# A change to a kernel

A Trainium2 kernel in raw Bass. Each change is traced through the code before it is run; then its result is given, and at the end why.

## The inputs

From the reference program:

~~~python
kernel_name = 'mk_metaformer_d2_conv_nchw2048_r4_3d731f'
~~~

The reference program's inputs, by name, type and shape:

~~~text
x: float32 [16, 512, 24, 12]
L0_conv_pe_W: float32 [512, 192]
L0_conv_pe_b: float32 [192]
L0_conv_ln_g: float32 [192]
L0_conv_ln_b: float32 [192]
L0_conv_in_W: float32 [192, 768]
L0_conv_conv_w: float32 [384, 1, 3]
L0_conv_conv_b: float32 [384]
L0_conv_xproj_W: float32 [384, 80]
L0_conv_dt_W: float32 [48, 384]
L0_conv_dt_b: float32 [384]
L0_conv_A_log: float32 [384, 16]
L0_conv_D_param: float32 [384]
L0_conv_out_W: float32 [384, 512]
L0_ffn_gate_up_proj: float32 [4, 512, 1024]
L0_ffn_down_proj: float32 [4, 512, 512]
L1_conv_pe_W: float32 [512, 192]
L1_conv_pe_b: float32 [192]
L1_conv_ln_g: float32 [192]
L1_conv_ln_b: float32 [192]
L1_conv_in_W: float32 [192, 768]
L1_conv_conv_w: float32 [384, 1, 3]
L1_conv_conv_b: float32 [384]
L1_conv_xproj_W: float32 [384, 80]
L1_conv_dt_W: float32 [48, 384]
L1_conv_dt_b: float32 [384]
L1_conv_A_log: float32 [384, 16]
L1_conv_D_param: float32 [384]
L1_conv_out_W: float32 [384, 512]
L1_ffn_router_gate: float32 [8, 512]
L1_ffn_expert_gate_up: float32 [8, 512, 512]
L1_ffn_expert_down: float32 [8, 256, 512]
~~~

## The kernel

This version passes the check below. Parts that the changes do not touch are left out, as marked.

~~~python
from contextlib import ExitStack
import concourse.bass as bass
import numpy as np
from concourse import mybir
P = 128
B, CH, H, W = 16, 512, 24, 12
S = H * W
T = B * S
KC = CH // P
HID, INNER, NS, RANK = 192, 384, 16, 48
HH = HID // 2
JC = INNER // P
# ... lines 13 to 15 left out
IB = B // 2
ROWT = S // 3
TILES = T // P
HALF = T // 2
E0, I0 = 4, 512
E1, I1 = 8, 256
PIECE = 1024
PE0 = KC * (2 * I0 + CH) // PIECE
PE1 = (KC * 2 * I1 + 2 * CH) // PIECE
NP0, NP1 = E0 * PE0, E1 * PE1
MT = 2 * TILES + E1
TL = TILES // 2
XG = 8
PG = 3
NPG = TL // PG
# ... lines 31 to 36 left out
QN = IB // QI
FN = 288
FC = HALF // E0 // FN
# ... lines 40 to 49 stand in the diff
XNR = 6
RC = 256
ROUND = 1.5 * 2 ** 23
# ... lines 53 to 57 left out
class Beside:
# ... lines 59 to 61 left out
    def upto(self, slot):
        while self.slot is not None and self.slot <= slot:
            self.slot = next(self.parts, None)
# ... lines 65 to 80 stand in the diff
def metaformer(nc, x, c_mat, c_ind, c_up, c_rout, pe_W, vec_hid, in_W, vec_inner, a_log, xproj, dt_W, out_W,
               w_ffn, router, out):
    f32, f32r, i32 = mybir.dt.float32, mybir.dt.float32r, mybir.dt.int32
# ... lines 84 to 86 left out
    stat_dram = nc.dram_tensor("stat_dram", (2, 2, E0, HALF // E0), f32, kind="Internal").ap()
    w0_dram = nc.dram_tensor("w0_dram", (HB, P, 2, PIECE), f32, kind="Internal").ap()
    w1_dram = nc.dram_tensor("w1_dram", (NP1, P, 2, PIECE), f32, kind="Internal").ap()
# ... lines 90 to 92 left out
    place_of = {q: i for i, (_, q, _) in enumerate(places) if q is not None}
    splits = [(slot, q, n, i) for i, (slot, q, n) in enumerate(places) if q is None or q < HB]
    split_of = {q: r for r, (_, q, _, _) in enumerate(splits) if q is not None}
    ctx = ExitStack()
    with ctx:
        def sb(name, shape, dt=f32, life=ctx):
            return life.enter_context(nc.sbuf_tensor("sb_" + name, shape, dt))
# ... lines 100 to 103 left out
        X = sb("X", [P, KC, T])
        mats = sb("mats", [P, 3, P])
        ident, ones, triu = mats[:, 0, :], mats[:, 1, :], mats[:, 2, :]
        ind = sb("ind", [P, PG, 6])
        half_neg = sb("half_neg", [P, TL])
        VE = sb("VE", [P, TL])
        MV = sb("MV", [P, TL, 2])
        ST6 = sb("ST6", [P, 2, PG, 6])
# ... lines 112 to 118 left out
        PS = ctx.enter_context(nc.psum_tensor("ps", [P, 8, 512], f32))
# ... lines 120 to 124 left out
        xnH = sb("xnH", [P, FC, KC, FN], f32r, ffn)
        xnL = sb("xnL", [P, FC, KC, FN], f32r, ffn)
# ... lines 127 to 132 left out
        itH = sb("itH", [P, FC, KC, FN], f32r, ffn)
        itL = sb("itL", [P, FC, KC, FN], f32r, ffn)
        sg = sb("sg", [P, FC, FN], f32, ffn)
# ... lines 136 to 187 left out
        dx = sb("dx", [P, JC, TT])
        ab = sb("ab", [P, JC, TT])
        delta, du, yy = acc, dx, ab
# ... lines 191 to 198 stand in the diff
        xtok = sb("xtok", [P, XR, CH], f32, patch)
        RI = sb("RI", [P, RRING, PG, RW], f32, patch)
        patch.close()
# ... lines 202 to 235 left out
        ptok_ready, ptok_T, p_ready, tok_ready = sem("ptok_ready"), sem("ptok_T"), sem("p_ready"), sem("tok_ready")
# ... lines 237 to 247 left out
        up_ready, up_added = sem("up_ready"), sem("up_added")
        lt_ready, lst_done, lmv_done, lve_ready, lrs_ready = (
            sem("lt_ready"), sem("lst_done"), sem("lmv_done"), sem("lve_ready"), sem("lrs_ready"))
        mr_ready, mrT, statT_ready, stats_out = sem("mr_ready"), sem("mrT"), sem("statT_ready"), sem("stats_out")
# ... lines 252 to 258 left out
        sg_ready, mul_done, it_hi, it_ready, dn_added = (
            sem("sg_ready"), sem("mul_done"), sem("it_hi"), sem("it_ready"), sem("dn_added"))
# ... lines 261 to 277 left out
        def tile_of(h, t):
            return slice(h * HALF + t * P, h * HALF + (t + 1) * P)
        def image_of(h, b):
            return slice((h * IB + b) * S, (h * IB + b + 1) * S)
# ... lines 282 to 289 stand in the diff
            return 16 * sum(1 for _, _, _, k in splits if k % RING == i % RING and k <= i)
        def loads(i):
            return 16 * sum(1 for k in range(i % RING, i + 1, RING) if places[k][1] is not None and places[k][1] >= HB)
        def place_free(eng, i):
            if i >= RING:
                _, q, n = places[i - RING]
                if q is not None:
                    eng.wait_ge(used, block_used(q))
                if q is None or q < HB:
                    eng.wait_ge(ring_stored[i % RING], stores(i - RING))
        def patch_buffers(c):
            if c == 1:
                return 0, 2, 3, xtok_b, RI_b, ptok_b
            return 4, 6, 7, xtok, RI, ptok
        block = ctx.enter_context(nc.Block())
        @block.sync
        def _(sp):
            sp.dma_start(mats[:, :, :], c_mat).then_inc(consts, 16)
            sp.wait_ge(ind_zero, 1)
            for o in range(PG):
# ... lines 310 to 312 left out
            def load_images(h):
                for b in range(h * IB, (h + 1) * IB):
                    sp.dma_start(X[:, :, b * S:(b + 1) * S], x[b].rearrange("(k p) s -> p k s", p=P))\
# ... lines 316 to 321 left out
            def load_raw(r):
                _, q, n, _ = splits[r]
                dst = raw[:, r % 2, :]
                if q is None:
                    sp.dma_start(dst, w_ffn[NP0 + n]).then_inc(raw_loaded[r % 2], 16)
                    return
                first_piece, b = q // PE0 % E0 * PE0, q % PE0
                if b < KC:
                    src = w_ffn[first_piece:first_piece + KC].rearrange("k p (u m n) -> m u p k n", u=2, m=KC)
                    to = dst.rearrange("p (k u n) -> p k u n", k=KC, u=2)
                    for u in range(2):
                        sp.dma_start(to[:, :, u, :], src[b, u]).then_inc(raw_loaded[r % 2], 16)
                else:
                    src = w_ffn[first_piece + KC:first_piece + PE0].rearrange("n p (r h c) -> h n p r c", r=2, h=2)
                    to = dst.rearrange("p (n r c) -> p n r c", n=2, r=2)
                    for n in range(2):
                        sp.dma_start(to[:, n, :, :], src[b - KC, n]).then_inc(raw_loaded[r % 2], 16)
            def raw_pieces():
                for r, (slot, q, n, i) in enumerate(splits):
# ... lines 341 to 344 left out
                    to = w1_dram[n] if q is None else w0_dram[q]
                    sp.dma_start(to, ring[:, i % RING, :, :].bitcast(f32)).then_inc(ring_stored[i % RING], 16)
            def second_layer():
                yield FFN - 12
                sp.wait_ge(up_added, 2 * 2 * IB)
# ... lines 350 to 357 left out
            def first_expert():
                yield 2 * FFN - 7
                sp.wait_ge(lo_done, len(splits))
                sp.wait_ge(used, 2 * FFN - (USES - 2 * PAIRS))
# ... lines 362 to 409 left out
        def _(pool):
            def patch(l, h, at, rate=1):
                c = 2 * l + h
                for g in range(NPG):
                    yield at + int((3 * g + 3) * rate)
                    pool.wait_ge(ve_ready, c * NPG + g + 1)
                    pool.tensor_tensor(pRS[:, g * PG:(g + 1) * PG], pVE[:, g * PG:(g + 1) * PG], half_neg[:, 0:PG],
                                       ALU.pow).then_inc(rs_ready, 1)
            def mixer(l, h, at, pace):
# ... lines 419 to 421 left out
                pool.tensor_tensor(rsh[:, :], veh[:, :], half_neg[0:TT, 0:1], ALU.pow).then_inc(rsh_ready, 1)
                for j in range(JC):
# ... lines 424 to 427 left out
                    else:
                        pool.wait_ge(scanned, c * JC + j)
# ... lines 430 to 442 stand in the diff
                for r, (slot, q, n, i) in enumerate(splits):
                    yield slot
                    pool.wait_ge(hi_done, r + 1)
                    to = ring[:, i % RING, :, :]
                    pool.tensor_tensor(to[:, 1, :], raw[:, r % 2, :], to[:, 0, :].bitcast(f32), ALU.subtract)\
                        .then_inc(lo_done, 1)
            def gather(i):
                h, m, r = i // NM, i % NM, i % XSR
                if m == 0:
                    pool.wait_ge(source_ready, h + 1)
                    for g in range(XNR // LG):
                        pool.wait_ge(xn_stored[g], 16 * (h + 1) * NLG // (XNR // LG))
                if i == 0:
                    pool.wait_ge(rm_free, 2 * E0 * FC)
                    pool.wait_ge(xn_ready, 2 * E0 * FC)
# ... lines 458 to 469 left out
            beside = [Beside(part) for part in (
                low_parts(), patch(0, 0, FIRST), mixer(0, 0, FIRST + 29, 1), patch(0, 1, FIRST + 27, 0.7), mixer(0, 1, 0, PACE),
                patch(1, 0, FFN, 0.8), mixer(1, 0, FFN + 23, 1))]
            for s in range(FIRST, 2 * FFN):
# ... lines 474 to 495 left out
        def _(pe):
            def three(out_ap, w, xh, xl, start, stop):
                pe.matmul(out_ap, w[0], xh, start=start, stop=False)
                pe.matmul(out_ap, w[1], xh, start=False, stop=False)
                return pe.matmul(out_ap, w[0], xl, start=False, stop=stop)
            def patch(l, h, at, rate=1):
                c = 2 * l + h
                tb, pb, qb, xt, ri, pk = patch_buffers(c)
                for t in range(TL + LAG):
                    yield at + int(t * rate)
# ... lines 506 to 512 stand in the diff
                        if l == 0:
                            pe.wait_ge(x_loaded[(h * HALF + (t + 1) * P - 1) // (S * B // XG)], 16 * (B // XG))
                        if t >= 2:
                            pe.wait_ge(xtok_ready, c * TL + t - 1)
                        for k in range(KC):
                            last = pe.transpose(PS[:, tb + t % 2, k * P:(k + 1) * P], X[:, k, tile_of(h, t)], ident)
                        last.then_inc(tp_ready, 1)
                    if t >= LAG:
                        i = t - LAG
                        if i % PG == 0:
                            pe.wait_ge(ri_ready, c * NPG + i // PG + 1)
                        cut = TT - 6 - 3 * (P * i // ROWT)
                        pe.matmul(PS[0:TT, pb, :], ri[:, i // PG % RRING, i % PG, cut:cut + TT], xt[:, i % XR, :],
# ... lines 526 to 528 left out
                for k in range(KC):
                    last = pe.transpose(PS[:, qb, k * TT:(k + 1) * TT], pk[:, k * P:(k + 1) * P], ident[0:TT, 0:TT])
                last.then_inc(ptok_T, 1)
            def mixer(l, h, at, pace):
# ... lines 533 to 539 stand in the diff
                    last = pe.matmul(PS[0:TT, 4, 0:HID], pT[:, h, k, :], peW[:, k, :], start=k == 0, stop=k == KC - 1)
                last.then_inc(tok_ready, 1)
                yield step(4)
                pe.wait_ge(tk_ready, c + 1)
                for i in range(2):
                    last = pe.transpose(PS[0:HH, 5, i * TT:(i + 1) * TT], tk[:, i * HH:(i + 1) * HH],
                                        ident[0:TT, 0:TT])
# ... lines 547 to 580 left out
                for j in range(JC):
                    yield step(28 + j // 2)
                    if j == 0:
                        pe.wait_ge(out_loaded, 16 * (c + 1))
                        pe.wait_ge(y_ready, c + 1)
                        pe.wait_ge(z_ready, c + 1)
# ... lines 587 to 597 stand in the diff
                        for k in (2 * i, 2 * i + 1):
# ... lines 599 to 618 stand in the diff
                        pe.wait_ge(rw_ready, 1)
                        pe.wait_ge(up_added, (c + 1) * 2 * IB)
                    if t >= 2:
                        pe.wait_ge(lt_free, h * TL + t - 1)
                        pe.wait_ge(logits_ready, h * TL + t - 1)
                    for k in range(KC):
                        cut = k % 2 * RC
                        last = pe.matmul(PS[:, 4 + 2 * (t % 2) + k // 2, cut:cut + P + E1], X[:, k, tile_of(h, t)],
                                         eyeR[:, k, :], start=True, stop=True)
                    last.then_inc(lt_ready, 1)
# ... lines 629 to 640 left out
            def weight(q, k, u):
                at = (2 * k + u) * P
                place = place_of[q] % RING
                return ring[:, place, 0, at:at + P], ring[:, place, 1, at:at + P]
            def block_ready(q):
                if q < HB:
# ... lines 647 to 654 stand in the diff
                    pe.wait_ge(p_ready, 2)
                if m == 0 and u == 0:
# ... lines 657 to 666 stand in the diff
                q = n * PE0 + KC + i
                if c == 0 and u == 0:
                    block_ready(q)
                if i == 0:
                    pe.wait_ge(mul_done if u else sg_ready, n * PAIRS + FC * (KC - 1) + c + 1)
                elif u == 0:
# ... lines 673 to 679 stand in the diff
            pe.wait_ge(consts, 16 + 32 * PG)
            beside = [Beside(part) for part in (
                patch(0, 0, FIRST), mixer(0, 0, FIRST + 29, 1), patch(0, 1, FIRST + 27, 0.7), mixer(0, 1, 0, PACE),
                patch(1, 0, FFN, 0.8), mixer(1, 0, FFN + 23, 1))]
# ... lines 684 to 690 stand in the diff
                for part in beside:
                    part.upto(s)
            for part in beside:
                part.finish()
            def transposes(i):
# ... lines 696 to 698 left out
                else:
                    pe.wait_ge(dn_added, 2 * E0 * 2 * FC)
                for k in range(KC):
                    last = pe.transpose(PS[:, 0, k * P:(k + 1) * P], xs[:, i % XSR, k * P:(k + 1) * P], ident)
# ... lines 703 to 775 left out
        def _(act):
            def patch(l, h, at, rate=1):
# ... lines 778 to 780 left out
                if c == 2:
                    act.wait_ge(up_added, c * 2 * IB)
                if c == 3:
                    act.wait_ge(target_ready, 1)
                    for g in range(XNR // LG):
                        act.wait_ge(xn_stored[g], 16 * NLG // (XNR // LG))
                for t in range(TL):
# ... lines 788 to 791 left out
                    act.activation(xt[:, t % XR, :], PS[:, tb + t % 2, :], ACT.Copy).then_inc(xtok_ready, 1)
                yield at + int(27 * rate)
                act.wait_ge(ptok_T, c + 1)
                act.activation(pT[:, h, :, :], PS[:, qb, 0:KC * TT].rearrange("p (k t) -> p k t", k=KC), ACT.Copy)\
                    .then_inc(p_ready, 1)
            def mixer(l, h, at, pace):
                c, step = 2 * l + h, lambda k: at + int(k * pace)
                yield at - (4 if c == 1 else 12)
                if c:
                    act.wait_ge(up_added, c * 2 * IB)
# ... lines 802 to 808 left out
                act.activation(uu[:, :, :], acc[:, :, :], ACT.Silu).then_inc(u_ready, 1)
# ... lines 810 to 826 left out
                if c == 2:
                    act.wait_ge(wb_ready, 1)
                    act.activation(wbar[:, :], PS[:, 5, 0:E1], ACT.Copy, scale=1.0 / CH).then_inc(wb_sb, 1)
                act.wait_ge(ab_ready, c + 1)
                act.activation(ab[:, :, :], ab[:, :, :], ACT.Exp, scale=-1.0).then_inc(ex_done, 1)
                act.wait_ge(ex_done, 2 * c + 1)
                act.activation(ab[:, :, :], ab[:, :, :], ACT.Ln, bias=1.0).then_inc(ex_done, 1)
                for j in range(JC):
                    for part in range(2):
# ... lines 836 to 842 left out
                        for n in range(part * NS // 2, (part + 1) * NS // 2):
                            last = act.activation(a1[:, j % 2, n, :].rearrange("p (b t) -> p b t", t=L)[:, :, 1:],
                                                  delta[:, j, :].rearrange("p (b t) -> p b t", t=L)[:, :, 1:],
                                                  ACT.Identity, scale=negA[:, j, n:n + 1], bias=1.0)
                    last.then_inc(a1_ready, 1)
                yield step(29)
                act.wait_ge(og_ready, c + 1)
                for q in range(QN):
# ... lines 851 to 865 stand in the diff
                act.dma_start(rout[:, :], c_rout).then_inc(rout_loaded, 16)
                def store(g):
                    act.wait_ge(xnorm, h * TL + (g + 1) * LG)
                    act.dma_start(xn_dram[h][g * LG * P:(g + 1) * LG * P].rearrange("(t p) c -> p t c", p=P),
                                  XN[:, g * LG % XNR:g * LG % XNR + LG, :]).then_inc(xn_stored[g % (XNR // LG)], 16)
                def normalise(g):
                    act.wait_ge(nmr_ready, h * NLG + g + 1)
                    for t in range(g * LG, (g + 1) * LG):
                        act.activation(XN[:, t % XNR, :], XN[:, t % XNR, :], ACT.Identity, scale=RS[:, t:t + 1],
                                       bias=nmr[:, t:t + 1]).then_inc(xnorm, 1)
                for t in range(TL + 6):
                    yield step(40 + t)
                    if t < TL:
                        act.wait_ge(lt_ready, c * TL + t + 1)
                        if t >= XNR and t % LG == 0:
                            g = t // LG
                            act.wait_ge(xn_stored[g % (XNR // LG)], 16 * (h * NLG // (XNR // LG) + g // (XNR // LG)))
                        act.activation(XN[:, t % XNR, :].rearrange("p (b k n) -> p b k n", b=2, k=2),
                                       PS[:, 4 + 2 * (t % 2):6 + 2 * (t % 2), :]
                                       .rearrange("p b (k n) -> p b k n", k=2)[:, :, :, 0:P], ACT.Copy)\
                            .then_inc(lt_free, 1)
                    if t >= 4 and t % LG == 0 and t // LG - 2 < NLG:
                        normalise(t // LG - 2)
                    if t >= 5 and t % LG == 1 and t // LG - 2 < NLG:
# ... lines 890 to 895 left out
                act.activation(scT["tot"][:, :, :], PS[:, 5, 0:TL * E1].rearrange("p (t e) -> p e t", e=E1), ACT.Copy)\
                    .then_inc(r_tot, 1)
            def high_parts():
                for r, (slot, q, n, i) in enumerate(splits):
# ... lines 900 to 902 left out
                    act.activation(ring[:, i % RING, 0, :], raw[:, r % 2, :], ACT.Copy).then_inc(hi_done, 1)
            def blocks_again():
                for q in range(HB, 2 * HB):
                    i, first = place_of[q], place_of[q - HB]
                    yield places[i][0]
                    place_free(act, i)
                    act.wait_ge(ring_stored[first % RING], stores(first))
                    act.dma_start(ring[:, i % RING, :, :].bitcast(f32), w0_dram[q - HB])\
                        .then_inc(w0_loaded[i % RING], 16)
# ... lines 912 to 919 stand in the diff
                              .rearrange("a e n -> e a n").broadcast_to((P, 2, FN))).then_inc(rm_loaded, 16)
            def norm_high(n, c):
                act.wait_ge(xr_ready, n * FC + c + 1)
                if n:
                    act.wait_ge(used, (n - 1) * USES + 2 * FC * (KC - 1) + 2 * c + 2)
                else:
# ... lines 926 to 953 stand in the diff
                if 0 <= s and n + 1 < 2 * E0 and i == 2 * PAIRS - 1:
                    norm_high(n + 1, 0)
                if 0 <= s and n + 1 < 2 * E0 and i == 2 * PAIRS + 4:
                    norm_high(n + 1, 1)
# ... lines 958 to 961 left out
            def x_hi(i):
# ... lines 963 to 965 left out
                act.activation(xtH[:, i % 2, :, :], PS[:, 0, :].rearrange("p (k n) -> p k n", n=P), ACT.Copy)\
                    .then_inc(xt_hi, 1)
            def silu_rows(i):
# ... lines 969 to 971 left out
                act.activation(sgt[:, :], PS[:, 1, 0:512:2], ACT.Silu).then_inc(sgt_ready, 1)
            def h_hi(i):
# ... lines 974 to 976 left out
                act.activation(htH[:, i % 2, :, :], PS[:, 2, 0:2 * P].rearrange("p (k n) -> p k n", n=P), ACT.Copy)\
                    .then_inc(ht_hi, 1)
            def y_copy(i):
# ... lines 980 to 982 left out
                act.activation(ysb[:, i % 2, :], PS[:, 3, :], ACT.Copy).then_inc(y_out, 1)
# ... lines 984 to 1044 left out
        def _(v):
# ... lines 1046 to 1053 left out
            def patch(l, h, at, rate=1):
                c = 2 * l + h
                tb, pb, qb, xt, ri, pk = patch_buffers(c)
                def patch_weights(g):
                    v.wait_ge(rs_ready, c * NPG + g + 1)
                    if g >= RRING:
                        v.wait_ge(pooled, c * TL + (g - RRING + 1) * PG)
                    v.tensor_tensor(ri[:, g % RRING, :, TT - 6:TT],
                                    pRS[:, g * PG:(g + 1) * PG].unsqueeze(2).broadcast_to((P, PG, 6)), ind[:, :, :],
                                    ALU.mult).then_inc(ri_ready, 1)
                yield at
                if c == 0:
                    v.wait_ge(consts, 16 + 32 * PG)
# ... lines 1067 to 1069 left out
                for t in range(TL):
# ... lines 1071 to 1073 left out
                    v.bn_stats(pST6[:, g % 2, t % PG, :], xt[:, t % XR, :]).then_inc(st_done, 1)
                    if t % PG == 0 and g:
                        patch_weights(g - 1)
                    if t % PG == PG - 1:
                        v.wait_ge(st_done, c * TL + t + 1)
                        for i in range(g * PG, t + 1):
                            v.bn_aggr(pMV[:, i, :], pST6[:, g % 2, i % PG, :]).then_inc(mv_done, 1)
# ... lines 1081 to 1092 left out
                v.tensor_scalar(pk[:, :], PS[0:TT, pb, :], mvp[:, 0:1], None, ALU.subtract).then_inc(ptok_ready, 1)
            def mixer(l, h, at, pace):
# ... lines 1095 to 1100 left out
                v.tensor_scalar(veh[:, :], mvh[:, 1:2], 1e-5, None, ALU.add).then_inc(veh_ready, 1)
# ... lines 1102 to 1105 left out
                v.tensor_tensor(tk[:, :], tk[:, :], vhid[:, 2, :], ALU.add).then_inc(tk_ready, 1)
# ... lines 1107 to 1133 left out
                v.tensor_scalar(negA[:, :, :], negA[:, :, :], -1.0, None, ALU.mult).then_inc(na_ready, 1)
# ... lines 1135 to 1139 left out
                v.tensor_tensor(du[:, :, :], delta[:, :, :], uu[:, :, :], ALU.mult).then_inc(du_ready, 1)
# ... lines 1141 to 1151 left out
                for j in range(JC):
# ... lines 1153 to 1161 left out
                    v.tensor_tensor_scan(flat(s), flat(s), flat(db[:, :, :]), 0.0, ALU.mult, ALU.add)\
# ... lines 1163 to 1168 left out
                    v.tensor_tensor(s, s, Bb[:, NS:, :], ALU.mult).then_inc(weighted, 1)
# ... lines 1170 to 1173 left out
                for j in range(JC):
                    link(v.scalar_tensor_tensor(yy[:, j, :], uu[:, j, :], vinn[:, j, 5:6], yy[:, j, :],
                                                ALU.mult, ALU.add))
                v.wait_ge(z_ready, c + 1)
                quad = lambda ap: ap.rearrange("p j (g t) -> p j g t", g=2)
                v.tensor_tensor(yz[:, :, :, 0:QT], quad(yy[:, :, :]), quad(sz[:, :, :]), ALU.mult).then_inc(y_ready, 1)
                yield step(29)
                for q in range(QN):
                    v.wait_ge(gh_ready, c * QN + q + 1)
                    last = v.tensor_tensor(gHL[P // 2:P, q, :], PS[q * P // 2:(q + 1) * P // 2, 7, :],
                                           gHL[0:P // 2, q, :].bitcast(f32), ALU.subtract)
# ... lines 1185 to 1216 stand in the diff
                    g = t // LG
                    v.bn_stats(ST6[:, g % 2, t % LG, :], XN[:, t % XNR, :]).then_inc(lst_done, 1)
                    if t % LG == 0 and g:
                        shift_rows(g - 1)
                    if t % LG == LG - 1:
                        v.wait_ge(lst_done, c * TL + t + 1)
                        for i in range(g * LG, t + 1):
                            v.bn_aggr(MV[:, i, :], ST6[:, g % 2, i % LG, :]).then_inc(lmv_done, 1)
                        v.wait_ge(lmv_done, c * TL + t + 1)
                        v.tensor_scalar(VE[:, g * LG:t + 1], MV[:, g * LG:t + 1, 1], 1e-5, None, ALU.add)\
                            .then_inc(lve_ready, 1)
                for t in range(TL + 1):
                    yield step(40 + t)
                    if t < TL:
                        v.wait_ge(lt_free, h * TL + t + 1)
                        banks = PS[:, 4 + 2 * (t % 2):6 + 2 * (t % 2), :].rearrange("p b (k n) -> p (b k) n", k=2)
                        v.tensor_reduce(logits[:, t, :], banks[:, :, P:P + E1].rearrange("p k e -> p e k"), AX.X,
                                        ALU.add).then_inc(logits_ready, 1)
# ... lines 1235 to 1237 left out
                shift_rows(NLG - 1)
# ... lines 1239 to 1246 left out
                link(v.tensor_tensor(A["log"], logits[:, :, :], by_tile(RS[:, :]), ALU.mult))
                link(v.tensor_reduce(Q["mx"], A["log"], AX.X, ALU.max))
                v.tensor_tensor(A["t"], A["log"], by_tile(Q["mx"]), ALU.subtract).then_inc(rexp_in, 1)
# ... lines 1250 to 1264 left out
                v.tensor_tensor(A["O"], A["oh1"], A["oh2"], ALU.add).then_inc(r_O, 1)
# ... lines 1266 to 1298 left out
                for k in range(2):
                    yield step(67 + 3 * k)
                    if k == 0:
                        for g in range(XNR // LG):
                            v.wait_ge(xn_stored[g], 16 * (h + 1) * NLG // (XNR // LG))
# ... lines 1304 to 1309 left out
                    v.tensor_tensor(oh_m[:, :, :], oh_m[:, :, :].bitcast(f32),
                                    number.unsqueeze(2).broadcast_to((P, TL, NMC)), ALU.mult).then_inc(oh_ready, 1)
# ... lines 1312 to 1319 left out
                link(v.tensor_reduce(F["expert"], less, AX.X, ALU.add))
                link(v.tensor_copy(tile_expert[:, h, :], F["expert"]))
                link(v.tensor_scalar(spare0[:, :], number[:, 0:1], float(2 * HALF - 1), None, ALU.add))
                link(v.tensor_scalar(F["spare"], iM, float(P), spare0[:, 0:1], ALU.mult, ALU.add))
# ... lines 1324 to 1326 left out
                link(v.tensor_tensor(F["number"], F["first"], PS[:, 7, 0:NMC], ALU.add))
                link(v.tensor_scalar(F["above"], F["number"], 0.0, None, ALU.is_gt))
                link(v.tensor_tensor(F["row"], F["number"], F["above"], ALU.subtract))
                v.tensor_copy(source[:, h, :], F["row"]).then_inc(source_ready, 1)
                link(v.tensor_scalar(F["second"], PS[:, 7, 0:NMC], 0.0, float(HALF), ALU.not_equal, ALU.mult))
                link(v.tensor_tensor(F["at"], F["row"], F["second"], ALU.add))
                link(v.tensor_tensor(F["at"], F["at"], F["spare"], ALU.subtract))
                link(v.tensor_tensor(F["at"], F["at"], F["above"], ALU.mult))
                link(v.tensor_tensor(F["at"], F["at"], F["spare"], ALU.add))
                v.tensor_copy(target[:, h, :], F["at"]).then_inc(target_ready, 1)
            def scale(n, c):
                v.wait_ge(rm_loaded, 16 * (n * FC + c + 1))
                v.tensor_tensor(xr[:, :, :], expert_tokens(n, c), rmb[:, 0:1, :].broadcast_to((P, KC, FN)),
                                ALU.mult).then_inc(scaled, 1)
            def shift(n, c):
                v.wait_ge(scaled, n * FC + c + 1)
                v.tensor_tensor(xr[:, :, :], xr[:, :, :], rmb[:, 1:2, :].broadcast_to((P, KC, FN)),
                                ALU.subtract).then_inc(xr_ready, 1)
                v.wait_ge(xr_ready, n * FC + c + 1)
                v.sem_inc(rm_free, 1)
            def norm_low(n, c):
                v.wait_ge(xn_hi, n * FC + c + 1)
                v.tensor_tensor(xnL[:, c, :, :], xr[:, :, :], xnH[:, c, :, :].bitcast(f32), ALU.subtract)\
# ... lines 1350 to 1363 stand in the diff
                v.tensor_tensor(dst, dst, PS[:, 2 * c:2 * c + 2, 0:FN], ALU.add).then_inc(dn_added, 1)
            beside = [Beside(part) for part in (
                patch(0, 0, FIRST), mixer(0, 0, FIRST + 29, 1), patch(0, 1, FIRST + 27, 0.7), mixer(0, 1, 0, PACE),
# ... lines 1367 to 1387 stand in the diff
                    if i == 2 * PAIRS + 2:
                        scale(n + 1, 1)
                    if i == 2 * PAIRS + 3:
                        shift(n + 1, 1)
                    if i == 2 * PAIRS + 5:
                        norm_low(n + 1, 1)
# ... lines 1394 to 1397 left out
            def x_lo(i):
                v.wait_ge(xt_hi, i + 1)
                v.tensor_tensor(xtL[:, i % 2, :, :], PS[:, 0, :].rearrange("p (k n) -> p k n", n=P),
                                xtH[:, i % 2, :, :].bitcast(f32), ALU.subtract).then_inc(xt_ready, 1)
            def hidden(i):
# ... lines 1403 to 1405 left out
                v.tensor_tensor(hh[:, :], sgt[:, :], PS[:, 1, 1:512:2], ALU.mult).then_inc(h_ready, 1)
            def h_lo(i):
                v.wait_ge(ht_hi, i + 1)
                v.tensor_tensor(htL[:, i % 2, :, :], PS[:, 2, 0:2 * P].rearrange("p (k n) -> p k n", n=P),
                                htH[:, i % 2, :, :].bitcast(f32), ALU.subtract).then_inc(ht_ready, 1)
            def combine(h, at):
                for t in range(TL + 2):
                    yield at + 4 * t + 3
                    n = h * TL + t
                    if t < TL:
# ... lines 1416 to 1418 left out
                        v.scalar_tensor_tensor(gt[:, n % 2, :], g12[:, n % GRING, 1, :], score[:, h, 1, t:t + 1],
                                               gs[:, n % 2, :], ALU.mult, ALU.add).then_inc(gt_ready, 1)
                    if t >= 2:
                        v.wait_ge(f_ready, n - 1)
                        dst = X[:, :, tile_of(h, t - 2)]
                        v.tensor_tensor(dst, dst, PS[:, 4 + (n - 2) % 4, :].rearrange("p (k n) -> p k n", n=P),
                                        ALU.add).then_inc(f_added, 1)
# ... lines 1426 to 1470 left out
def kernel(**inputs):
# ... lines 1472 to 1491 left out
    def pieces(a, n):
# ... lines 1493 to 1508 left out
~~~

## The check

Each version is built for the chip and then run in the instruction-level simulator with its race detector on. The run must end, and the outputs must be finite and agree with the reference within bounds. A version can fail by a data race, a semaphore race, a deadlock, NaN or inf, wrong values, a read of memory that it has not written, or a refusal by the build. The simulator fills memory that was never written with NaN and refuses most reads of bytes that still belong to an earlier tile. The race detector takes semaphore waits and drains, with what follows from them, as order. Queue order serves between TensorE's matmuls and transposes, except in the row-tile case below; on another engine it does not order a compute instruction's write after an earlier compute instruction's read, whatever the distance. It also counts as data races, when nothing orders them, two engines on one PSUM bank and 32-partition quadrant, reads included; two matmuls from different row tiles of one tiling mode into one bank and quadrant; and two Pool instructions in which different Q7 cores both read or both write the same 16 partitions, the cores being counted from each operand's start partition. A wait on an engine's compute instruction covers its earlier compute instructions. Most reads of SBUF or PSUM bytes last written under another tensor's name are refused, padding included.

## Change 1, to the kernel above

~~~diff
--- before.py
+++ after.py
@@ -40,10 +40,12 @@
 PAIRS = KC * FC
 USES = 2 * KC * FC + KC * FC
 FFN = E0 * USES
-FIRST = -96
+FIRST = -84
 PACE = 1.15
 LATE = 1.15
 RING = 3
+AHEAD = 3
+TG = TL // FC
 HB = E0 * PE0
 LG = 2
 NLG = TL // LG
@@ -65,16 +67,27 @@
     def finish(self):
         while self.slot is not None:
             self.slot = next(self.parts, None)
+def pair_of(n, i):
+    if n or i >= FC * AHEAD:
+        return i // FC, i % FC
+    return i % AHEAD, i // AHEAD
+def pair_at(n, m, c):
+    return FC * m + c if n or m >= AHEAD else AHEAD * c + m
+def block_used(q):
+    n, m = q // PE0, q % PE0
+    if m < KC:
+        return n * USES + 2 * (pair_at(n, m, FC - 1) + 1)
+    return n * USES + (m + 1) * 2 * FC
 def ring_schedule():
-    blocks = [(4 * q - 7, q, None) for q in range(2 * HB)]
-    pieces = [(-38 + 5 * i, None, i) for i in range(6)]
+    blocks = [((-12, -10, -3)[q] if q < AHEAD else 4 * q - 7, q, None) for q in range(2 * HB)]
+    pieces = [(-44 + 5 * i, None, i) for i in range(6)]
     pieces += [(16 * i + 2, None, 6 + i) for i in range(6)]
     pieces += [(FFN + 6 * i + 2, None, 12 + i) for i in range(12)]
     order = []
     for slot, q, n in sorted(blocks + pieces, key=lambda part: part[0]):
         if len(order) >= RING:
             before = order[-RING]
-            free = before[0] + 5 if before[1] is None else 4 * before[1] + 4
+            free = before[0] + 5 if before[1] is None else block_used(before[1])
             slot = max(slot, free)
         order.append((slot, q, n))
     return order
@@ -191,8 +204,8 @@
         bc = sb("bc", [2 * NS, TT])
         dl = sb("dl", [RANK, TT])
         negA = sb("negA", [P, JC, NS])
-        MR = sb("MR", [P, 2 * TL])
-        statT = sb("statT", [2 * TL, E0, P // E0])
+        MR = sb("MR", [P, FC, 2, TG])
+        statT = sb("statT", [2 * TG, E0, P // E0])
         patch = ExitStack()
         ptok = sb("ptok", [TT, CH], f32, patch)
         patch.close()
@@ -282,8 +295,6 @@
         def expert_tokens(n, c):
             half = X[:, :, n // E0 * HALF:(n // E0 + 1) * HALF].rearrange("p k (t e) -> p k e t", e=E0)
             return half[:, :, n % E0, c * FN:(c + 1) * FN]
-        def block_used(q):
-            return q // PE0 * USES + (q % PE0 + 1) * 2 * FC
         def y_stores(h, r):
             return 16 * (((h + 1) * NM - r + 1) // 2)
         def stores(i):
@@ -430,13 +441,15 @@
                     pool.tensor_tensor(db[:, :, :], du[:, j:j + 1, :].broadcast_to((P, NS, TT)),
                                        Bb[:, 0:NS, :], ALU.mult).then_inc(db_ready, 1)
                 if l == 0:
-                    yield step(54)
-                    pool.wait_ge(lve_ready, h + 1)
-                    pool.tensor_tensor(MR[:, 0:TL], VE[:, :], half_neg[:, :], ALU.pow).then_inc(lrs_ready, 1)
+                    for g in range(FC):
+                        yield step((42, 50)[g])
+                        pool.wait_ge(lve_ready, h * FC + g + 1)
+                        pool.tensor_tensor(MR[:, g, 0, :], VE[:, g * TG:(g + 1) * TG], half_neg[:, 0:TG], ALU.pow)\
+                            .then_inc(lrs_ready, 1)
                 else:
                     for g in range(NLG):
                         yield step(42 + 2 * g)
-                        pool.wait_ge(lve_ready, 2 + h * NLG + g + 1)
+                        pool.wait_ge(lve_ready, 2 * FC + h * NLG + g + 1)
                         pool.tensor_tensor(RS[:, g * LG:(g + 1) * LG], VE[:, g * LG:(g + 1) * LG], half_neg[:, 0:LG],
                                            ALU.pow).then_inc(lrs_ready, 1)
             def low_parts():
@@ -506,7 +519,7 @@
                     if t == 0 and l:
                         pe.wait_ge(dn_added, (h + 1) * E0 * 2 * FC)
                     if t == 0 and c == 2:
-                        pe.wait_ge(statT_ready, 2)
+                        pe.wait_ge(statT_ready, 2 * FC)
                     if t == 0 and c == 3:
                         pe.wait_ge(target_ready, 1)
                     if t < TL:
@@ -533,7 +546,7 @@
                 c, step = 2 * l + h, lambda k: at + int(k * pace)
                 yield step(0)
                 if c == 1:
-                    pe.wait_ge(statT_ready, c)
+                    pe.wait_ge(statT_ready, FC)
                 pe.wait_ge(lw, (l + 1) * 6 * 16)
                 pe.wait_ge(p_ready, c + 1)
                 for k in range(KC):
@@ -587,11 +600,12 @@
                     last = pe.matmul(PS[:, 7, :], yz[:, j, :, :].rearrange("p g t -> p (g t)"), outW[:, j, :],
                                      start=j == 0, stop=j == JC - 1)
                 last.then_inc(og_ready, 1)
-                for b in range(IB):
-                    yield step(31 + b)
+                def upsample(b):
                     if b == 0:
                         pe.wait_ge(up_ready_m, 1)
                         pe.wait_ge(g_ready, c + 1)
+                    if l == 0 and b == IB // FC:
+                        pe.wait_ge(lst_done, c * TL + TG)
                     for i in range(2):
                         if b:
                             pe.wait_ge(up_added, c * 2 * IB + 2 * (b - 1) + i + 1)
@@ -599,20 +613,41 @@
                             last = pe.matmul(PS[:, 4 + k, 0:S], gHL[:, b // QI, k * P:(k + 1) * P], upM[:, b % QI, :],
                                              start=True, stop=True)
                         last.then_inc(up_ready, 1)
+                def tokens_of(q):
+                    if q % TG == 0:
+                        pe.wait_ge(up_added, c * 2 * IB + (q // TG + 1) * 2 * IB // FC)
+                        if q:
+                            pe.wait_ge(statT_ready, h * FC + q // TG)
+                    if q >= 4:
+                        pe.wait_ge(lst_done, c * TL + q - 3)
+                    for k in range(KC):
+                        last = pe.transpose(PS[:, 4 + q % 4, k * P:(k + 1) * P], X[:, k, tile_of(h, q)], ident)
+                    last.then_inc(lt_ready, 1)
+                def rows_of_tiles(g):
+                    pe.wait_ge(mr_ready, h * FC + g + 1)
+                    pe.transpose(PS[0:2 * TG, 6, 3 * P:4 * P], MR[:, g, :, :].rearrange("p a t -> p (a t)"), ident)\
+                        .then_inc(mrT, 1)
                 if l == 0:
-                    for q in range(TL):
-                        yield step(40 + q * 2 // 3)
-                        if q == 0:
-                            pe.wait_ge(up_added, (c + 1) * 2 * IB)
-                        if q >= 4:
-                            pe.wait_ge(lst_done, c * TL + q - 3)
-                        for k in range(KC):
-                            last = pe.transpose(PS[:, 4 + q % 4, k * P:(k + 1) * P], X[:, k, tile_of(h, q)], ident)
-                        last.then_inc(lt_ready, 1)
-                    yield step(57)
-                    pe.wait_ge(mr_ready, h + 1)
-                    pe.transpose(PS[0:2 * TL, 6, 0:P], MR[:, :], ident).then_inc(mrT, 1)
+                    for b in range(IB // FC):
+                        yield step(31 + b)
+                        upsample(b)
+                    for q in range(TG):
+                        yield step(35 + q * 2 // 3)
+                        tokens_of(q)
+                    for b in range(IB // FC, IB):
+                        yield step(38 + b)
+                        upsample(b)
+                    yield step(45)
+                    rows_of_tiles(0)
+                    for q in range(TG, TL):
+                        yield step(46 + (q - TG) // 3)
+                        tokens_of(q)
+                    yield step(53)
+                    rows_of_tiles(1)
                     return
+                for b in range(IB):
+                    yield step(31 + b)
+                    upsample(b)
                 for t in range(TL):
                     yield step(40 + t)
                     if t == 0:
@@ -647,8 +682,9 @@
                     pe.wait_ge(lo_done, split_of[q] + 1)
                 else:
                     pe.wait_ge(w0_loaded[place_of[q] % RING], loads(place_of[q]))
-            def gate_up(n, m, c, u):
-                q, pair = n * PE0 + m, n * PAIRS + FC * m + c
+            def gate_up(n, i, u):
+                m, c = pair_of(n, i)
+                q, pair, bank = n * PE0 + m, n * PAIRS + i, 2 * (i % 2) + u
                 if c == 0 and u == 0:
                     block_ready(q)
                 if q == 0 and c == 0 and u == 0:
@@ -657,10 +693,10 @@
                     pe.wait_ge(xn_ready, n * FC + c + 1)
                     if n:
                         pe.wait_ge(dn_added, n * 2 * FC - FC + c + 1)
-                if m:
-                    pe.wait_ge(mul_done if u else sg_ready, pair - FC + 1)
+                if i >= 2:
+                    pe.wait_ge(mul_done if u else sg_ready, pair - 1)
                 for k in range(KC):
-                    last = three(PS[:, 2 * c + u, 0:FN], weight(q, k, u), xnH[:, c, k, :], xnL[:, c, k, :],
+                    last = three(PS[:, bank, 0:FN], weight(q, k, u), xnH[:, c, k, :], xnL[:, c, k, :],
                                  k == 0, k == KC - 1)
                 last.then_inc(used, 1)
             def down(n, i, c, u):
@@ -673,7 +709,7 @@
                     pe.wait_ge(dn_added, n * 2 * FC + c + 1)
                 for k in range(KC):
                     if i == 0 and u == 0:
-                        pe.wait_ge(it_ready, n * PAIRS + FC * k + c + 1)
+                        pe.wait_ge(it_ready, n * PAIRS + pair_at(n, k, c) + 1)
                     last = three(PS[:, 2 * c + u, 0:FN], weight(q, k, u), itH[:, c, k, :], itL[:, c, k, :],
                                  k == 0, k == KC - 1)
                 last.then_inc(used, 1)
@@ -684,7 +720,7 @@
             for s in range(FIRST, 2 * FFN):
                 n, i = s // USES, s % USES
                 if 0 <= s and i < 2 * PAIRS:
-                    gate_up(n, i // (2 * FC), i // 2 % FC, i % 2)
+                    gate_up(n, i // 2, i % 2)
                 elif 0 <= s:
                     i -= 2 * PAIRS
                     down(n, i // (2 * FC), i // 2 % FC, i % 2)
@@ -851,15 +887,19 @@
                     act.activation(gHL[0:P // 2, q, :], PS[q * P // 2:(q + 1) * P // 2, 7, :], ACT.Copy)\
                         .then_inc(gh_ready, 1)
                 if l == 0:
-                    yield step(57)
-                    act.wait_ge(mrT, h + 1)
-                    act.activation(statT[:, :, :], PS[0:2 * TL, 6, 0:P].rearrange("p (g e) -> p e g", e=E0), ACT.Copy)\
-                        .then_inc(statT_ready, 1)
-                    yield step(58)
-                    act.wait_ge(statT_ready, h + 1)
-                    to = stat_dram[h].rearrange("a e (t g) -> a t e g", g=P // E0)
-                    for a in range(2):
-                        act.dma_start(to[a], statT[a * TL:(a + 1) * TL, :, :]).then_inc(stats_out, 16)
+                    for g in range(FC):
+                        yield step((45, 53)[g])
+                        act.wait_ge(mrT, h * FC + g + 1)
+                        if h + g:
+                            act.wait_ge(stats_out, 32 * (h * FC + g))
+                        act.activation(statT[:, :, :], PS[0:2 * TG, 6, 3 * P:4 * P]
+                                       .rearrange("p (g e) -> p e g", e=E0), ACT.Copy).then_inc(statT_ready, 1)
+                        yield step((46, 54)[g])
+                        act.wait_ge(statT_ready, h * FC + g + 1)
+                        to = stat_dram[h].rearrange("a e (t g) -> a t e g", g=P // E0)
+                        for a in range(2):
+                            act.dma_start(to[a, g * TG:(g + 1) * TG], statT[a * TG:(a + 1) * TG, :, :])\
+                                .then_inc(stats_out, 16)
                     return
                 yield step(38)
                 act.wait_ge(y_ready, c + 1)
@@ -912,8 +952,8 @@
             def raw_count(r):
                 return sum(16 if splits[i][1] is None else 32 for i in range(r % 2, r + 1, 2))
             def norm_rows(n, c):
-                if n % E0 == 0 and c == 0:
-                    act.wait_ge(stats_out, 32 * (n // E0 + 1))
+                if n % E0 == 0:
+                    act.wait_ge(stats_out, 32 * (n // E0 * FC + c + 1))
                 if n + c:
                     act.wait_ge(rm_free, n * FC + c)
                 act.dma_start(rmb[:, :, :], stat_dram[n // E0, :, n % E0:n % E0 + 1, c * FN:(c + 1) * FN]
@@ -926,28 +966,33 @@
                     act.wait_ge(up_ready_m, 1)
                 act.activation(xnH[:, c, :, :], xr[:, :, :], ACT.Copy).then_inc(xn_hi, 1)
             def silu(n, pair):
-                c = pair % FC
+                b = pair % 2
                 act.wait_ge(used, n * USES + 2 * pair + 1)
-                if n * PAIRS + pair >= FC:
-                    act.wait_ge(it_ready, n * PAIRS + pair - FC + 1)
-                act.activation(sg[:, c, :], PS[:, 2 * c, 0:FN], ACT.Silu).then_inc(sg_ready, 1)
+                if n * PAIRS + pair >= 2:
+                    act.wait_ge(it_ready, n * PAIRS + pair - 1)
+                act.activation(sg[:, b, :], PS[:, 2 * b, 0:FN], ACT.Silu).then_inc(sg_ready, 1)
             def hidden_high(n, pair):
                 act.wait_ge(mul_done, n * PAIRS + pair + 1)
-                act.activation(itH[:, pair % FC, pair // FC, :], sg[:, pair % FC, :], ACT.Copy).then_inc(it_hi, 1)
+                m, c = pair_of(n, pair)
+                act.activation(itH[:, c, m, :], sg[:, pair % 2, :], ACT.Copy).then_inc(it_hi, 1)
             beside = [Beside(part) for part in (
                 high_parts(), blocks_again(), patch(0, 0, FIRST), mixer(0, 0, FIRST + 29, 1), patch(0, 1, FIRST + 27, 0.7),
                 mixer(0, 1, 0, PACE), patch(1, 0, FFN, 0.8), mixer(1, 0, FFN + 23, 1))]
             for s in range(FIRST, 2 * FFN):
                 n, i = s // USES, s % USES
+                if s == -8:
+                    norm_rows(0, 0)
+                if s == -6:
+                    norm_high(0, 0)
                 if s == 0:
-                    for c in range(FC):
-                        norm_rows(0, c)
-                        norm_high(0, c)
+                    norm_rows(0, 1)
                 if 0 <= s and i < 2 * PAIRS and i % 2 == 0:
                     silu(n, i // 2)
                 if 0 <= s and 2 <= i <= 2 * PAIRS and i % 2 == 0:
                     hidden_high(n, i // 2 - 1)
-                if 0 <= s and n + 1 < 2 * E0 and i == 1:
+                if s == 4:
+                    norm_high(0, 1)
+                if 0 <= s and n + 1 < 2 * E0 and i == (1 if n else 7):
                     norm_rows(n + 1, 0)
                 if 0 <= s and n + 1 < 2 * E0 and i == 2 * PAIRS - 5:
                     norm_rows(n + 1, 1)
@@ -1185,32 +1230,55 @@
                     if q < QN - 1:
                         link(last)
                 last.then_inc(g_ready, 1)
-                for b in range(IB):
-                    yield step(31 + b)
+                def add_image(b):
                     for i in range(2):
                         v.wait_ge(up_ready, c * 2 * IB + 2 * b + i + 1)
                         dst = X[:, 2 * i:2 * i + 2, image_of(h, b)]
                         v.tensor_tensor(dst, dst, PS[:, 4 + 2 * i:6 + 2 * i, 0:S], ALU.add).then_inc(up_added, 1)
+                def token_stats(q):
+                    g = q // PG
+                    v.wait_ge(lt_ready, c * TL + q + 1)
+                    v.bn_stats(ST6[:, g % 2, q % PG, :], PS[:, 4 + q % 4, :]).then_inc(lst_done, 1)
+                    if q % PG == PG - 1:
+                        v.wait_ge(lst_done, c * TL + q + 1)
+                        for i in range(g * PG, q + 1):
+                            v.bn_aggr(MV[:, i, :], ST6[:, g % 2, i % PG, :]).then_inc(lmv_done, 1)
+                def variances(g):
+                    v.wait_ge(lmv_done, c * TL + (g + 1) * TG)
+                    v.tensor_scalar(VE[:, g * TG:(g + 1) * TG], MV[:, g * TG:(g + 1) * TG, 1], 1e-5, None, ALU.add)\
+                        .then_inc(lve_ready, 1)
+                def shifts(g):
+                    v.wait_ge(lrs_ready, h * FC + g + 1)
+                    v.tensor_tensor(MR[:, g, 1, :], MR[:, g, 0, :], MV[:, g * TG:(g + 1) * TG, 0], ALU.mult)\
+                        .then_inc(mr_ready, 1)
                 if l == 0:
-                    for q in range(TL):
-                        yield step(41 + q * 2 // 3)
-                        g = q // PG
-                        v.wait_ge(lt_ready, c * TL + q + 1)
-                        v.bn_stats(ST6[:, g % 2, q % PG, :], PS[:, 4 + q % 4, :]).then_inc(lst_done, 1)
-                        if q % PG == PG - 1:
-                            v.wait_ge(lst_done, c * TL + q + 1)
-                            for i in range(g * PG, q + 1):
-                                v.bn_aggr(MV[:, i, :], ST6[:, g % 2, i % PG, :]).then_inc(lmv_done, 1)
-                    yield step(54)
-                    v.wait_ge(lmv_done, (c + 1) * TL)
-                    v.tensor_scalar(VE[:, :], MV[:, :, 1], 1e-5, None, ALU.add).then_inc(lve_ready, 1)
-                    yield step(55)
-                    v.wait_ge(lrs_ready, h + 1)
-                    v.tensor_tensor(MR[:, TL:], MR[:, 0:TL], MV[:, :, 0], ALU.mult).then_inc(mr_ready, 1)
+                    for b in range(IB // FC):
+                        yield step(31 + b)
+                        add_image(b)
+                    for q in range(TG):
+                        yield step(36 + q * 2 // 3)
+                        token_stats(q)
+                    yield step(41)
+                    variances(0)
+                    for b in range(IB // FC, IB):
+                        yield step(38 + b)
+                        add_image(b)
+                        if b == IB // FC + 1:
+                            shifts(0)
+                    for q in range(TG, TL):
+                        yield step(47 + (q - TG) // 3)
+                        token_stats(q)
+                    yield step(50)
+                    variances(1)
+                    yield step(51)
+                    shifts(1)
                     return
+                for b in range(IB):
+                    yield step(31 + b)
+                    add_image(b)
                 def shift_rows(g):
                     sl = slice(g * LG, (g + 1) * LG)
-                    v.wait_ge(lrs_ready, 2 + h * NLG + g + 1)
+                    v.wait_ge(lrs_ready, 2 * FC + h * NLG + g + 1)
                     v.scalar_tensor_tensor(nmr[:, sl], MV[:, sl, 0], -1.0, RS[:, sl], ALU.mult, ALU.mult)\
                         .then_inc(nmr_ready, 1)
                 def router_stats(t):
@@ -1350,14 +1418,15 @@
                     .then_inc(xn_ready, 1)
                 v.wait_ge(xn_ready, n * FC + c + 1)
             def multiply(n, pair):
-                c = pair % FC
+                b = pair % 2
                 v.wait_ge(sg_ready, n * PAIRS + pair + 1)
                 v.wait_ge(used, n * USES + 2 * pair + 2)
-                v.tensor_tensor(sg[:, c, :], sg[:, c, :], PS[:, 2 * c + 1, 0:FN], ALU.mult).then_inc(mul_done, 1)
+                v.tensor_tensor(sg[:, b, :], sg[:, b, :], PS[:, 2 * b + 1, 0:FN], ALU.mult).then_inc(mul_done, 1)
             def hidden_low(n, pair):
                 v.wait_ge(it_hi, n * PAIRS + pair + 1)
-                v.tensor_tensor(itL[:, pair % FC, pair // FC, :], sg[:, pair % FC, :],
-                                itH[:, pair % FC, pair // FC, :].bitcast(f32), ALU.subtract).then_inc(it_ready, 1)
+                m, c = pair_of(n, pair)
+                v.tensor_tensor(itL[:, c, m, :], sg[:, pair % 2, :], itH[:, c, m, :].bitcast(f32), ALU.subtract)\
+                    .then_inc(it_ready, 1)
             def add_down(n, i, c):
                 v.wait_ge(used, n * USES + 2 * PAIRS + 2 * FC * i + 2 * c + 2)
                 dst = expert_tokens(n, c)[:, 2 * i:2 * i + 2, :]
@@ -1367,21 +1436,27 @@
                 patch(1, 0, FFN, 0.8), mixer(1, 0, FFN + 23, 1))]
             for s in range(FIRST, 2 * FFN):
                 n, i = s // USES, s % USES
-                if s == 0:
-                    for c in range(FC):
-                        scale(0, c)
-                        shift(0, c)
-                        norm_low(0, c)
+                if s == -7:
+                    scale(0, 0)
+                if s == -6:
+                    shift(0, 0)
+                if s == -5:
+                    norm_low(0, 0)
+                if s == 4:
+                    scale(0, 1)
+                    shift(0, 1)
                 if 0 <= s and i < 2 * PAIRS and i % 2 == 1:
                     multiply(n, i // 2)
+                if s == 5:
+                    norm_low(0, 1)
                 if 0 <= s and 2 <= i <= 2 * PAIRS and i % 2 == 0:
                     hidden_low(n, i // 2 - 1)
                 if 0 <= s and i > 2 * PAIRS and i % 2 == 1:
                     add_down(n, (i - 2 * PAIRS) // (2 * FC), (i - 2 * PAIRS) // 2 % FC)
                 if 0 <= s and n + 1 < 2 * E0:
-                    if i == 6:
+                    if i == (6 if n else 10):
                         scale(n + 1, 0)
-                    if i == 8:
+                    if i == (8 if n else 11):
                         shift(n + 1, 0)
                     if i == 2 * PAIRS:
                         norm_low(n + 1, 0)
~~~

### Trace

**Step 1. Hunks in order.**
- Constants: FIRST −96 → −84, new AHEAD=3, TG=TL/FC. With T=4608 and HALF=2304: TL=18, FC=2304/4/288=2, TG=9, PE0=6, PAIRS=8, USES=24, FFN=96.
- `pair_of`, `pair_at`, module-level `block_used`, and `ring_schedule` with new slots: ring order and `used` thresholds.
- `MR` [P,2,2,9] and `statT` [18,4,32]: reshaped.
- Local `block_used` removed.
- Pool: MR rows in two groups, `lve_ready` counted 2 per half; layer 1 offset becomes 2·FC.
- PE patch and mixer: `statT_ready` thresholds 2·FC and FC.
- PE mixer: `upsample`, `tokens_of`, `rows_of_tiles` interleaved. Banks 4 to 7; the row transpose, already in bank 6, moves to columns 384:512.
- PE `gate_up`: banks 2·(i%2)+u, pair order changed; `down` waits `pair_at`.
- ACT: statT copy and stores in two groups; `norm_rows` threshold; `silu`/`hidden_high` index sg by pair parity; norm slots move.
- DVE: `add_image`, `token_stats`, `variances`, `shifts` interleaved; multiply/hidden_low indices; norm slots move.

**Step 2. Pair order.** For n=0, i=0..5 gives (m,c) = (0,0),(1,0),(2,0),(0,1),(1,1),(2,1); i=6,7 gives (3,0),(3,1). `pair_at(0,m,c)` returns 2c+m·… as written `AHEAD * c + m`: (2,1) → 5, and m=3 → FC·3+c = 6,7. These are inverses. For n≥1 both are the old order. `block_used(0)` = 2·(3+1) = 8, which is s=0..7, right after pair 3. `block_used(2)`=12. For m=4, (4+1)·4=20: uses 16..19 belong to down block 0. Consistent.

**Step 3. Ring order.** Do the new slots invert anything? Pieces land at −44, −39, …, −19; blocks 0,1,2 at −12, −10, −3, each after the piece three places earlier plus 5. The next entry is piece 6, nominally slot 2, with `before` = block 0, so slot 8. Block 3 (nominal 5) follows block 1, so slot 10, and is first used by pair 6 at s=12. Block 4 waits on block 2, slot 12, first used at s=16. Each free condition lies before the slot, so no cycle shows here.

**Step 4. gate_up banks.** Pair i writes banks 2(i%2) and 2(i%2)+1. For i=2, gate waits `sg_ready >= pair - 1` = 1, that is silu of pair 0, which read bank 0; up waits `mul_done >= 1`, which read bank 1. Pair 7 waits 6, the count through pair 5. For n≥1, pairs 0 and 1 have c=0 and c=1, so their banks equal 2c+u and the `dn_added` wait still names those banks. sg: silu of pair 2 waits `it_ready >= 1`, the last reader of sg[0]. These close.

**Step 5. Group geometry.** Images 0..3 cover 4·288=1152 tokens, tiles 0..8 cover 9·128=1152. `tokens_of(0)` waits `up_added >= c*16+8`, all four images. `tokens_of(9)` waits c*16+16. Expert tokens (n,c=0) are the t-indices 0..287, tokens 0..1151, so the early normalisation reads finished X tokens. PG=3 divides 9, so `variances(0)` waiting `lmv_done` 9 is met.

**Step 6. Deadlock in the mixer?** DVE: add 0..3, stats 0..8, variances(0), add 4, add 5, shifts(0), add 6, add 7, stats 9..17. PE: up 0..3, tokens 0..8, up 4..7, rows(0), tokens 9..17, rows(1). `upsample(4)` waits `lst_done` 9, produced before add 4. `shifts(0)` waits `lrs_ready` 1 from Pool, which waits `lve_ready` 1, already given. rows(0) waits `mr_ready` 1. No cycle.

**Step 7. Bank sharing in the same sequence.** Every upsample pair i=1 writes banks 6 and 7: `PS[:, 4 + k, 0:S]` with k=2,3. DVE then reads `PS[:, 4 + 2 * i:6 + 2 * i, 0:S]`, for i=1 banks 6 and 7, all partitions, after `up_ready`. Next in PE order:
`rows_of_tiles(0)`: `pe.wait_ge(mr_ready, h * FC + g + 1)` then a transpose into `PS[0:2 * TG, 6, 3 * P:4 * P]`.
Partitions 0:18 are quadrant 0 and bank 6 is the same bank. Columns 384:512 miss 0:288, but the PSUM page says that disjoint columns of one bank and quadrant still collide. Does anything order this transpose after the DVE add of image 7?

**Step 8. Counts for h=0, c=0.** In `upsample(7)`, i=1, PE waits `up_added >= 2*6+1+1` = 14, which is image 6 complete. It issues the matmuls and raises `up_ready` to 16. DVE add (7,1) begins on `up_ready >= 16` and raises `up_added` to 16. PE meanwhile reaches rows(0), whose wait is `mr_ready >= 1`. That increment comes from `shifts(0)`, called `if b == IB // FC + 1`, b=5. It covers DVE work through image 5 only. The wait for `up_added` 16 sits in `tokens_of(9)`, after the transpose. So the transpose write and the add (7,1) read of bank 6 are unordered.

**Step 9. Could another part put a wait between?** `yield step(38 + b)` with b=7 is step 45, and the next is `yield step(45)`: the same slot, so `Beside.upto` runs both without leaving the generator. Mixer(0,0) starts at −84+29=−55, making this s=−10, before any `gate_up`. Nothing intervenes. The printed code from `upsample(7)` to the transpose has no omitted lines. The same sequence repeats at h=1: `mr_ready >= 3` comes from that half's shifts(0), again after image 5.

**Step 10. Consequence on ACT.** ACT waits `mrT` 1 and reads bank 6, columns 384:512. This also is unordered with the DVE read of bank 6 for image 7, and reads against reads count.

**Step 11. rows(1).** It follows `tokens_of(17)`, whose bank is 4+17%4=5. Tile 14 used bank 6; `tokens_of(17)` waits `lst_done` for 14 tiles (q−3), i.e. through tile 13, but `mr_ready` 2 comes from shifts(1), after all stats. That one is ordered.

**Step 12. Statistics and norms.** statT group 1 waits `stats_out` 32 before overwriting, and both earlier DMAs must be full for 32. `norm_rows(0,0)` waits 32, `norm_rows(0,1)` waits 64, last group of half 1 waits 128. The second group's DMAs are issued only after the first 32, so early counts cannot mix. `norm_low(0,0)` at −5 precedes scale(0,1) at 4 on xr. The aliasing of xnH is in left-out lines.

**Step 13. Forecast.** The certain fault is the PE row transpose into bank 6 against the DVE add of image 7 in the first mixer, at s=−10, before the FFN. Data on the simulator would likely stay right since columns differ, so the race detector is what should stop the run. No build refusal or earlier hang appeared in the printed lines.

Verdict before the run: it fails with a data race (chance of passing: 4 in 100).

### Result

The version failed with a data race.

~~~text
PsumBankConflict: PSUM bank conflict (core 0): DVE READ(ps) and the earlier PE WRITE(ps) both use PSUM bank 6, partitions 0-31, and nothing orders them: the earlier instruction is PE instruction #287 and engine DVE is only synchronized with PE instructions through #286.
Prior Instruction I-1880 :  PE Matmult wait:S[mr_ready]>=1 out=[dt.float32@ps_set+3456:[[4096, 18], [1, 128]]] in=[dt.float32@sb_mats_set:[[384, 128], [1, 128]], dt.float32@sb_MR_set:[[36, 128], [1, 18]]] start_tensor_calc=True stop_tensor_calc=True is_transpose=True tile_size=(128, 32) tile_position=(0, 0)  update:S[mrT]++1
Current Instruction I-19801 : DVE TensorTensor wait:S[up_ready]>=16 out=[dt.float32@sb_X_set+11232:[[18432, 128], [4608, 2], [1, 288]]] in=[dt.float32@sb_X_set+11232:[[18432, 128], [4608, 2], [1, 288]], dt.float32@ps_set+3072:[[4096, 128], [512, 2], [1, 288]]] op=AluOpType.add  update:S[up_added]++1
~~~

## Trying a fix

Step 8 found this fault. PE instruction #287, waiting `mr_ready` >= 1, is `rows_of_tiles(0)`; the DVE add waiting `up_ready` >= 16 reads bank 6 for image 7. The transpose needs a wait for all of its half's `up_added` increments.

~~~diff
--- before.py
+++ after.py
@@ -625,4 +625,5 @@
                     last.then_inc(lt_ready, 1)
                 def rows_of_tiles(g):
+                    pe.wait_ge(up_added, (c + 1) * 2 * IB)
                     pe.wait_ge(mr_ready, h * FC + g + 1)
                     pe.transpose(PS[0:2 * TG, 6, 3 * P:4 * P], MR[:, g, :, :].rearrange("p a t -> p (a t)"), ident)\
~~~

The wait reaches 16 in half 0 and 32 in half 1, after image 7 is added, so both halves are closed. All upsampling matmuls stand before it on PE, and DVE needs nothing from the transpose to finish those adds, so no cycle arises. `tokens_of(9)` already waits for `statT_ready` before bank 6 is reused. The remaining risk is a second fault in the earlier norm slots or in buffers whose aliasing is left out. Chance of passing: 77 in 100.

The patched version passed the check.

The patched version passes the whole check, so the order on bank 6 holds in both halves on the simulator; it was not run on a chip. The patch cures the fault. It gives up the overlap of the group 0 transpose with the last image adds. For group 1 the added wait asks for a count that `tokens_of(9)` has already awaited, so it adds no order there.

## Why change 1 failed

The rule is on the Trainium skill's PSUM page: two engines on one bank and 32-partition quadrant need an order, disjoint columns included. Before the change the single transpose came after all adds and statistics of its half, because its `mr_ready` count was raised only after them.

A chip would be harmed if the two overlap: the page gives `PSUM_COLLISION` and wrong read data, with no arbitration (not run).

The trace in hindsight. The forecast before the run was right, and steps 7 and 8 decided it. The message prints the same operands: `ps_set+3456` is 3072 + 384, and `sb_X_set+11232` is 2 × 4608 + 7 × 288, image 7. Step 2's broken-off "2c+m" is replaced there by the code's `AHEAD * c + m`. Step 10's ACT read against the DVE read, and step 9's repeat at h=1, are real by the code but are not in the message; the patched version orders both through the same wait. Step 12 left the `xnH` aliasing to lines not printed. The failing run stopped before the FFN; the patched version ran to the end and passed, so no second fault showed there or in the orders of steps 3 and 4.

To carry over. When work on a PSUM bank is interleaved more finely, recheck each access to that bank and quadrant, reads included, against the accesses of the other engines: a semaphore raised midway through an engine's sequence covers only the instructions before it, and disjoint columns do not help.
